# A change to a kernel

A Trainium2 kernel in Tile. Each change is traced through the code before it is run; then its result is given, and at the end why.

## The inputs

From the reference program:

~~~python
kernel_name = 'mk_decoder_postln_d1_seqx_r4_25ef60'
~~~

The reference program's inputs, by name, type and shape:

~~~text
x: float32 [32, 256, 256]
ctx_1024: float32 [32, 256, 256]
L0_attn_W_in: float32 [1024, 256]
L0_attn_b_in: float32 [1024]
L0_attn_conv_w: float32 [512, 1, 3]
L0_attn_conv_b: float32 [512]
L0_attn_W_x: float32 [96, 512]
L0_attn_W_dt: float32 [512, 64]
L0_attn_b_dt: float32 [512]
L0_attn_A_log: float32 [512, 16]
L0_attn_W_out: float32 [256, 512]
L0_attn_b_out: float32 [256]
L0_xattn_w_q: float32 [256, 256]
L0_xattn_b_q: float32 [256]
L0_xattn_w_k: float32 [256, 256]
L0_xattn_b_k: float32 [256]
L0_xattn_w_v: float32 [256, 256]
L0_xattn_b_v: float32 [256]
L0_xattn_w_o: float32 [256, 256]
L0_xattn_b_o: float32 [256]
L0_ffn_w1: float32 [8, 256, 704]
L0_ffn_w3: float32 [8, 256, 704]
L0_ffn_w2: float32 [8, 704, 256]
~~~

## The kernel

This version passes the check below. Lines that stand in the diff are not repeated here, as marked.

~~~python
from contextlib import ExitStack
import concourse.bass as bass
import concourse.tile as tile
from concourse import mybir
from concourse.masks import make_identity
from concourse._compat import with_exitstack
F32 = mybir.dt.float32
AF = mybir.ActivationFunctionType
ALU = mybir.AluOpType
AX = mybir.AxisListType
PSUM = bass.MemoryType.PSUM
DRAM = bass.MemoryType.DRAM
P = 128
B, L, D = 32, 256, 256
DI, NS, DTR = 512, 16, 64
NDC = DI // P
CHUNK = 64
NL = 8
DL = 16
NQ = NS // NL
GB = 2
STRIP = DL * GB
# ... lines 23 to 34 stand in the diff
    nc = tc.nc
    cpool = ctx.enter_context(tc.tile_pool(name="const", bufs=1))
    dram = ctx.enter_context(tc.tile_pool(name="dram", bufs=1, space=DRAM))
    ident = cpool.tile([P, P], F32, name="ident")
    make_identity(nc, ident)
    power = cpool.tile([P, 2, 1], F32, name="power")
    nc.gpsimd.memset(power, -0.5)
    x2d = dram.tile([B, L, D], F32, name="x2d")
    def layernorm(pool, tiles):
        n = len(tiles)
        mv = pool.tile([P, n, 2], F32, tag="ln_mv", name="ln_mv")
        for i, t in enumerate(tiles):
            st = pool.tile([P, 6], F32, tag="ln_st", name="ln_st")
# ... lines 48 to 59 stand in the diff
                t, t, AF.Identity, bias=off[:, i, :], scale=rstd[:, i, :]
            )
    with ExitStack() as ph:
        ph.enter_context(tc.manual_schedule())
        wp = ph.enter_context(tc.tile_pool(name="w", bufs=1))
        keep = ph.enter_context(tc.tile_pool(name="keep", bufs=1))
# ... lines 66 to 78 stand in the diff
            nc.sync.dma_start(xs[b], a["x"][b].rearrange("(t p) d -> p t d", p=P))
        def load_ctx(b):
            cts[b] = unit2.tile([P, 2, L], F32, tag="ctxT", name=f"ctxT_{b}")
            nc.sync.dma_start(cts[b], a["ctxT"][b].rearrange("(k p) t -> p k t", p=P))
        load_x(0)
        def weight(name, rows, cols):
            t = wp.tile([P, rows // P, cols], F32, name=name)
            nc.sync.dma_start(t, a[name].rearrange("(k p) c -> p k c", p=P))
            return t
        def column(name, cols):
            t = wp.tile([P, cols], F32, name=name)
            nc.sync.dma_start(t, a[name])
            return t
        def row(name):
            t = wp.tile([P, D], F32, name=name)
            nc.sync.dma_start(t, a[name].partition_broadcast(P))
            return t
        w_in = weight("w_in", D, 2 * DI)
        b_in = column("b_in", 2 * NDC)
        conv_w = column("conv_w", NDC * 3)
        conv_b = column("conv_b", NDC)
        w_x = weight("w_x", DI, DTR + 2 * NS)
        w_dt = wp.tile([DTR, DI], F32, name="w_dt")
        nc.sync.dma_start(w_dt, a["w_dt"])
        b_dt = column("b_dt", NDC)
        a_neg = wp.tile([P, NJ, GB, NDC * NQ], F32, name="a_neg")
        src = a["a_log"].rearrange("(j r g) (k n) -> j g k r n", r=DL, g=GB, n=NL)
        for k in range(NDC * NQ):
            for j in range(NJ):
                for g in range(GB):
                    nc.sync.dma_start(a_neg[:, j, g, k : k + 1], src[j, g, k].unsqueeze(2))
        nc.scalar.activation(a_neg, a_neg, AF.Exp)
        nc.vector.tensor_scalar_mul(a_neg, a_neg, -1.0)
        b_out = row("b_out")
        w_k = weight("w_k", D, NG * P)
        b_k = column("b_k", NG)
        w_v = weight("w_v", D, D)
        w_out = weight("w_out", DI, D)
        w_q = weight("w_q", D, NG * P)
# ... lines 118 to 124 stand in the diff
        taps = keep.tile([P, NDC * 3, P], F32, name="taps")
        for i in range(NDC * 3):
            nc.vector.tensor_scalar_mul(taps[:, i, :], ident, conv_w[:, i : i + 1])
        das = []
        for i in range(3):
            t = keep.tile([P, GB, NQ, L], F32, name=f"da_{i}")
            nc.gpsimd.memset(t, 0.0)
            das.append(t)
        sel_y = keep.tile([P, GB, STRIP], F32, name="sel_y")
        nc.gpsimd.memset(sel_y, 0.0)
        for g in range(GB):
            at = sel_y[:, g].rearrange("p (r g) -> p g r", g=GB)[:, g]
            nc.gpsimd.memset(at, 1.0)
            for base, sign in ((0, 1), (NL - 1, -1)):
                nc.gpsimd.affine_select(
                    out=at,
                    in_=at,
                    compare_op=ALU.is_ge,
                    fill=0.0,
                    base=base,
                    pattern=[[-sign * NL, DL]],
                    channel_multiplier=sign,
                )
        sel_b = keep.tile([DTR + NS, NQ, P], F32, name="sel_b")
        nc.gpsimd.memset(sel_b, 0.0)
        nc.gpsimd.affine_select(
            out=sel_b.rearrange("k q (r n) -> k q r n", n=NL),
            in_=sel_b.rearrange("k q (r n) -> k q r n", n=NL),
            compare_op=ALU.not_equal,
            fill=1.0,
            base=-DTR,
            pattern=[[-NL, NQ], [0, DL], [-1, NL]],
            channel_multiplier=1,
        )
        v = keep.tile([P, 2, H, 32], F32, name="v")
        nc.gpsimd.memset(v, 0.0)
# ... lines 161 to 166 stand in the diff
        nc.vector.tensor_copy(bv, b_v.to_broadcast([P, 2, P]))
        ps = bank("ps_bv")
        for k in range(2):
            nc.tensor.matmul(ps[:, :D], bv[:, k, :], w_o[:, k, :], start=(k == 0), stop=(k == 1))
        nc.vector.tensor_tensor(b_o, ps[:, :D], b_o, ALU.add)
        def transposes(src):
            ps = bank("ps_tr").rearrange("p (k t n) -> p k t n", k=2, t=2)
            for k in range(2):
                for t in range(2):
                    nc.tensor.transpose(ps[:, k, t, :], src[:, t, k * P : (k + 1) * P], ident)
            return ps.rearrange("p k t n -> p k (t n)")
        def product(name, lefts, rights, halves=2):
            ps = bank(name).rearrange("p (j n) -> p j n", j=2)
            for j in range(halves):
                terms = list(zip(lefts(j), rights(j)))
                for k, (l, r) in enumerate(terms):
                    nc.tensor.matmul(
                        ps[:, j, :], l, r, start=(k == 0), stop=(k == len(terms) - 1)
                    )
# ... lines 186 to 198 stand in the diff
                    "ps_in",
                    lambda j: [
                        w_in[:, k, (2 * m2 + j) * P : (2 * m2 + j + 1) * P] for k in range(2)
# ... lines 202 to 213 stand in the diff
            sress[b] = sres
            for c in range(NDC):
                m = NDC + c
# ... lines 217 to 222 stand in the diff
                    lambda j: [taps[:, 3 * (2 * c2 + j) + k, :] for k in range(3)],
                    lambda j: [xpad[:, 2 * c2 + j, k : k + L] for k in range(3)],
                )
# ... lines 226 to 238 stand in the diff
                nc.tensor.matmul(
                    ps[:R], w_x[:, k, :], u[:, k, :], start=(k == 0), stop=(k == NDC - 1)
                )
# ... lines 242 to 251 stand in the diff
                    lambda j: [w_dt[:, (2 * c2 + j) * P : (2 * c2 + j + 1) * P]],
                    lambda j: [xp[:DTR]],
                )
                for c2 in range(2)
# ... lines 256 to 278 stand in the diff
            nc.sync.dma_start(dds[b][1].rearrange("(c p) t -> p c t", p=P), u)
            load_c(b)
        loads, c_bcs, b_bcs, das_of, bus, hs = {}, {}, {}, {}, {}, {}
        def load_step(i):
            b, k = divmod(i, NBLK)
            t = ldp.tile([P, 2, GB, L], F32, tag="ld", name=f"ld_{b}_{k}")
            for s in range(2):
                src = dds[b][s, k * STRIP : (k + 1) * STRIP].rearrange("(r g) t -> r (g t)", g=GB)
                nc.sync.dma_start(
                    t[:, s].rearrange("p g t -> p (g t)"),
                    src.unsqueeze(1).to_broadcast([DL, NL, GB * L]),
                )
            loads[i] = t
        def load_c(b):
            t = unit2.tile([P, NQ, L], F32, tag="c_bc", name=f"c_bc_{b}")
            for q in range(NQ):
                src = bcds[b][q * NL : (q + 1) * NL]
                nc.sync.dma_start(t[:, q], src.unsqueeze(0).to_broadcast([DL, NL, L]))
            c_bcs[b] = t
        def spread_b(b):
            t = ps_bu.tile([P, NQ, L], F32, tag="b_bc", name=f"b_bc_{b}")
            xp = xps.pop(b)
            for q in range(NQ):
                nc.tensor.matmul(
                    t[:, q, :], sel_b[:, q, :], xp[: DTR + NS], start=True, stop=True
                )
            b_bcs[b] = t
        def decay(i):
            k = i % NBLK
            c, j = k // NJ, k % NJ
            da = das_of[i] = das[i % len(das)]
            for g in range(GB):
                for q in range(NQ):
                    nc.scalar.activation(
                        da[:, g, q].rearrange("p (k t) -> p k t", t=CHUNK)[:, :, 1:],
                        loads[i][:, 0, g].rearrange("p (k t) -> p k t", t=CHUNK)[:, :, 1:],
                        AF.Exp,
                        scale=a_neg[:, j, g, c * NQ + q : c * NQ + q + 1],
                    )
        def inject(i):
            bu = bus[i] = ps_bu.tile([P, GB, NQ, L], F32, tag="bu", name="bu")
            nc.vector.tensor_tensor(
                bu,
                loads.pop(i)[:, 1].unsqueeze(2).to_broadcast([P, GB, NQ, L]),
                b_bcs[i // NBLK].unsqueeze(1).to_broadcast([P, GB, NQ, L]),
                ALU.mult,
            )
        def recur(i):
            h = hs[i] = hp.tile([P, GB, NQ, L], F32, tag="h", name="h")
            nc.vector.tensor_tensor_scan(
                h.rearrange("p g q t -> p (g q t)"),
                das_of.pop(i).rearrange("p g q t -> p (g q t)"),
                bus.pop(i).rearrange("p g q t -> p (g q t)"),
                0.0,
                op0=ALU.mult,
                op1=ALU.add,
            )
        def weigh(i):
            c_bc = c_bcs[i // NBLK].unsqueeze(1).to_broadcast([P, GB, NQ, L])
            nc.gpsimd.tensor_tensor(hs[i], hs[i], c_bc, ALU.mult)
        def reduce(i):
            y = bank("y")[:, :L]
            for g in range(GB):
                for q in range(NQ):
                    for j in range(NJ):
                        nc.tensor.matmul(
                            y[32 * j : 32 * j + 32, :],
                            sel_y[:, g, :],
                            hs[i - NJ + 1 + j][:, g, q, :],
                            start=(g == 0 and q == 0),
                            stop=(g == GB - 1 and q == NQ - 1),
                            tile_position=(0, 32 * j),
                            skip_group_check=True,
                        )
            for j in range(NJ):
                del hs[i - j]
            return y
        def gate(i, y):
            b, c = i // NBLK, i % NBLK // NJ
            if c == 0:
                ygs[b] = unit1.tile([P, NDC, L], F32, tag="yg", name=f"yg_{b}")
            nc.vector.tensor_tensor(ygs[b][:, c, :], y, sress[b][:, c, :], ALU.mult)
# ... lines 361 to 366 stand in the diff
                lambda t: [w_out[:, k, :] for k in range(NDC)],
            )
            def project(w, src, g2):
                return product(
                    "ps_qk",
                    lambda j: [w[:, k, (2 * g2 + j) * P : (2 * g2 + j + 1) * P] for k in range(2)],
                    lambda j: [src[:, k, :] for k in range(2)],
                )
            def biased(dst, bias, pss):
                for g in range(NG):
                    nc.scalar.activation(
                        dst[:, g, :], pss[g // 2][:, g % 2], AF.Identity, bias=bias[:, g : g + 1]
                    )
            pss = [project(w_k, ctxT, g2) for g2 in range(2)]
# ... lines 381 to 411 stand in the diff
                for t in range(2):
                    for j in range(4):
                        r = 32 * j
                        nc.tensor.matmul(
                            ss[j][:, t, :],
                            left[r : r + 32, g, t * P : (t + 1) * P],
                            right[r : r + 32, g, :],
                            start=True,
                            stop=True,
# ... lines 421 to 431 stand in the diff
                for j in range(2):
                    for t in range(2):
                        nc.tensor.transpose(ps[:, j, t, :], mpad[:, t, 2 * g2 + j, :], ident)
                pss.append(ps)
            yield
            for g2, ps in enumerate(pss):
                q2 = qT[:, 2 * g2 : 2 * g2 + 2, :]
# ... lines 439 to 456 stand in the diff
                            stop=(k == 1),
# ... lines 458 to 473 stand in the diff
                nc.vector.reciprocal(rec, o[:, :, :, DK : DK + 1])
                nc.vector.tensor_tensor(
                    att[:, :, g2 * HH : (g2 + 1) * HH, :],
                    o[:, :, :, :DK],
# ... lines 478 to 547 stand in the diff
                load_ctx(b)
                spread_b(b)
            if i + AHEAD < STEPS:
                load_step(i + AHEAD)
            if i + 2 < STEPS:
                decay(i + 2)
# ... lines 554 to 675 stand in the diff
        p = np.zeros((H, 32) + w.shape[1:], w.dtype)
        p[:, :DK] = w.reshape((H, DK) + w.shape[1:])
        return p
    def columns(v):
        v = v.reshape(-1, P, int(np.prod(v.shape[1:], dtype=int)))
        return v.transpose(1, 0, 2).reshape(P, -1)
    b_k = heads(i["L0_xattn_b_k"])
    b_k[:, DK] = 1.0
    return {
        "x": i["x"],
        "ctxT": i["ctx_1024"].transpose(0, 2, 1),
        "w_in": i["L0_attn_W_in"].T,
        "b_in": columns(i["L0_attn_b_in"]),
        "conv_w": columns(i["L0_attn_conv_w"]),
        "conv_b": columns(i["L0_attn_conv_b"]),
        "w_x": i["L0_attn_W_x"].T,
        "w_dt": i["L0_attn_W_dt"].T,
        "b_dt": columns(i["L0_attn_b_dt"]),
        "a_log": columns(i["L0_attn_A_log"]),
        "w_out": i["L0_attn_W_out"].T,
        "b_out": i["L0_attn_b_out"],
        "w_q": heads(i["L0_xattn_w_q"]).reshape(NG * P, D).T,
        "b_q": columns(heads(i["L0_xattn_b_q"]).reshape(-1)),
        "w_k": heads(i["L0_xattn_w_k"]).reshape(NG * P, D).T,
        "b_k": columns(b_k.reshape(-1)),
        "w_v": i["L0_xattn_w_v"].T,
        "b_v": i["L0_xattn_b_v"],
        "w_o": i["L0_xattn_w_o"].T,
        "b_o": i["L0_xattn_b_o"],
        "w1": i["L0_ffn_w1"],
        "w3": i["L0_ffn_w3"],
        "w2": i["L0_ffn_w2"],
    }
def kernel(**inputs):
    import numpy as np
    import concourse.bacc as bacc
    from concourse.bass_utils import run_bass_kernel_spmd
    nc = bacc.Bacc("TRN2", target_bir_lowering=False, num_devices=1)
    arrays, aps = {}, {}
    for name, v in _laid_out({k: np.asarray(v) for k, v in inputs.items()}).items():
        v = np.ascontiguousarray(v)
        arrays[f"in_{name}"] = v
        aps[name] = nc.dram_tensor(
            f"in_{name}", v.shape, mybir.dt.from_np(v.dtype), kind="ExternalInput"
        ).ap()
    out = nc.dram_tensor("out", (B, L, D), F32, kind="ExternalOutput").ap()
    with tile.TileContext(nc) as tc:
        decoder_kernel(tc, aps, out)
    r = run_bass_kernel_spmd(nc, [arrays], core_ids=[0])
    return r.results[0]["out"]
~~~

## The check

Each version is built for the chip and then run in the instruction-level simulator with its race detector on. The run must end, and the outputs must be finite and agree with the reference within bounds. A version can fail by a data race, a semaphore race, a deadlock, NaN or inf, wrong values, a read of memory that it has not written, or a refusal by the build. The simulator fills memory that was never written with NaN and refuses most reads of bytes that still belong to an earlier tile. Tile gives a tile its slot at its first write; tiles of one tag take their slots in the order in which the code first writes them, while other ready work may be reordered; a deadlock over slots is found when the kernel is built. The race detector takes semaphore waits and drains, with what follows from them, as order. Queue order serves between TensorE's matmuls and transposes, except in the row-tile case below; on another engine it does not order a compute instruction's write after an earlier compute instruction's read, whatever the distance. It also counts as data races, when nothing orders them, two engines on one PSUM bank and 32-partition quadrant, reads included; two matmuls from different row tiles of one tiling mode into one bank and quadrant; and two Pool instructions in which different Q7 cores both read or both write the same 16 partitions, the cores being counted from each operand's start partition. A wait on an engine's compute instruction covers its earlier compute instructions. Most reads of SBUF or PSUM bytes last written under another tensor's name are refused, padding included.

## Change 1, to the kernel above

~~~diff
--- before.py
+++ after.py
@@ -23,12 +23,17 @@
 NBLK = DI // STRIP
 NJ = P // STRIP
 STEPS = B * NBLK
-AHEAD = 5
+AHEAD = 4
+HBUFS = 6
+RING = 5
 H, DK = 16, 16
 NG = 4
 E, FF = 8, 704
 NFC = 6
 CT = L // E
+GE = P // CT
+UNITS = B // GE * (E // 2)
+LAG = 6
 EPS = 1e-5
 @with_exitstack
 def decoder_kernel(ctx: ExitStack, tc: tile.TileContext, a: dict, out: bass.AP):
@@ -48,12 +53,14 @@
             nc.vector.bn_stats(st, t)
             nc.vector.bn_aggr(mv[:, i, :], st)
         yield
+        yield
         rstd = pool.tile([P, n, 1], F32, tag="ln_rstd", name="ln_rstd")
         nc.gpsimd.tensor_scalar_add(rstd, mv[:, :, 1:2], EPS)
         nc.gpsimd.tensor_tensor(rstd, rstd, power[:, :n, :], ALU.pow)
         off = pool.tile([P, n, 1], F32, tag="ln_off", name="ln_off")
         nc.gpsimd.tensor_tensor(off, mv[:, :, 0:1], rstd, ALU.mult)
         nc.gpsimd.tensor_scalar_mul(off, off, -1.0)
+        yield
         yield
         for i, t in enumerate(tiles):
             nc.scalar.activation(
@@ -66,13 +73,15 @@
         unit1 = ph.enter_context(tc.tile_pool(name="unit1", bufs=1))
         unit2 = ph.enter_context(tc.tile_pool(name="unit2", bufs=2))
         unit3 = ph.enter_context(tc.tile_pool(name="unit3", bufs=3))
-        esp = ph.enter_context(tc.tile_pool(name="esp", bufs=6))
+        esp = ph.enter_context(tc.tile_pool(name="esp", bufs=4))
+        halves = ph.enter_context(tc.tile_pool(name="halves", bufs=2))
+        fw = ph.enter_context(tc.tile_pool(name="fw", bufs=3))
         ldp = ph.enter_context(tc.tile_pool(name="ldp", bufs=AHEAD + 1))
-        hp = ph.enter_context(tc.tile_pool(name="hp", bufs=7))
+        hp = ph.enter_context(tc.tile_pool(name="hp", bufs=HBUFS))
         small = ph.enter_context(tc.tile_pool(name="small", bufs=4))
         bcd = ph.enter_context(tc.tile_pool(name="bcd", bufs=2, space=DRAM))
         ps_bu = ph.enter_context(tc.tile_pool(name="ps_bu", bufs=1, space=PSUM))
-        ps_mm = ph.enter_context(tc.tile_pool(name="ps_mm", bufs=5, space=PSUM))
+        ps_mm = ph.enter_context(tc.tile_pool(name="ps_mm", bufs=RING, space=PSUM))
         xs, cts = {}, {}
         def load_x(b):
             xs[b] = unit3.tile([P, 2, D], F32, tag="x", name=f"x_{b}")
@@ -118,7 +127,7 @@
         b_q = column("b_q", NG)
         w_o = weight("w_o", D, D)
         b_o = row("b_o")
-        b_v = column_v = wp.tile([P, 2, 1], F32, name="b_v")
+        b_v = wp.tile([P, 2, 1], F32, name="b_v")
         nc.sync.dma_start(b_v, a["b_v"].rearrange("(k p o) -> p k o", p=P, o=1))
         xpad = keep.tile([P, NDC, L + 2], F32, name="xpad")
         nc.gpsimd.memset(xpad[:, :, :2], 0.0)
@@ -161,6 +170,15 @@
         nc.gpsimd.memset(v[:, :, :, DK : DK + 1], 1.0)
         mpad = keep.tile([P, 2, NG, P], F32, name="mpad")
         nc.gpsimd.memset(mpad, 0.0)
+        live = 0
+        def take(n):
+            nonlocal live
+            while live + n > RING:
+                yield
+            live += n
+        def done(n):
+            nonlocal live
+            live -= n
         def bank(name):
             return ps_mm.tile([P, 2 * L], F32, tag="mm", name=name)
         bv = unit1.tile([P, 2, P], F32, tag="xT", name="bv")
@@ -186,13 +204,12 @@
             return ps
         xps, dds, sress, bcds, ygs = {}, {}, {}, {}, {}
         def pre(b):
+            yield from take(1)
             ps = transposes(xs[b])
             yield
             xT = unit1.tile([P, 2, L], F32, tag="xT", name=f"xT_{b}")
             nc.scalar.copy(xT, ps)
-            nc.gpsimd.tensor_tensor(
-                xs[b], xs[b], b_out.unsqueeze(1).to_broadcast([P, 2, D]), ALU.add
-            )
+            done(1)
             yield
             def project(m2):
                 return product(
@@ -202,12 +219,18 @@
                     ],
                     lambda j: [xT[:, k, :] for k in range(2)],
                 )
+            yield from take(2)
             pss = [project(m2) for m2 in range(2)]
             yield
+            nc.gpsimd.tensor_tensor(
+                xs[b], xs[b], b_out.unsqueeze(1).to_broadcast([P, 2, D]), ALU.add
+            )
             for c in range(NDC):
                 nc.scalar.activation(
                     xpad[:, c, 2:], pss[c // 2][:, c % 2], AF.Identity, bias=b_in[:, c : c + 1]
                 )
+            done(2)
+            yield from take(2)
             pss = [project(m2) for m2 in range(2, 4)]
             yield
             sres = unit2.tile([P, NDC, L], F32, tag="sres", name=f"sres_{b}")
@@ -217,6 +240,8 @@
                 nc.scalar.activation(
                     sres[:, c, :], pss[c // 2][:, c % 2], AF.Identity, bias=b_in[:, m : m + 1]
                 )
+            done(2)
+            yield from take(2)
             pss = [
                 product(
                     "ps_conv",
@@ -226,13 +251,16 @@
                 for c2 in range(2)
             ]
             yield
+            expert_step(True)
             nc.scalar.activation(sres, sres, AF.Silu)
             u = unit1.tile([P, NDC, L], F32, tag="u", name=f"u_{b}")
             for c in range(NDC):
                 nc.scalar.activation(
                     u[:, c, :], pss[c // 2][:, c % 2], AF.Silu, bias=conv_b[:, c : c + 1]
                 )
-            yield
+            done(2)
+            yield
+            yield from take(1)
             ps = bank("ps_x")[:, :L]
             R = DTR + 2 * NS
             for k in range(NDC):
@@ -242,10 +270,12 @@
             yield
             xp = unit2.tile([P, L], F32, tag="xp", name=f"xp_{b}")
             nc.scalar.copy(xp[:R], ps[:R])
+            done(1)
             xps[b] = xp
             bcds[b] = bcd.tile([NS, L], F32, tag="bcd", name=f"bcd_{b}")
             nc.sync.dma_start(bcds[b], xp[DTR + NS : R])
             yield
+            yield from take(2)
             pss = [
                 product(
                     "ps_dt",
@@ -256,23 +286,28 @@
             ]
             yield
             z = unit1.tile([P, NDC, L], F32, tag="delta", name=f"delta_{b}")
-            e = unit1.tile([P, NDC, L], F32, tag="e", name=f"ez_{b}")
-            for dst, f in ((e, AF.Abs), (z, AF.Relu)):
-                for c in range(NDC):
+            es = [halves.tile([P, 2, L], F32, tag="e", name=f"ez_{b}") for _ in range(2)]
+            for c in range(NDC):
+                for dst, f in ((es[c // 2][:, c % 2, :], AF.Abs), (z[:, c, :], AF.Relu)):
                     nc.scalar.activation(
-                        dst[:, c, :], pss[c // 2][:, c % 2], f, bias=b_dt[:, c : c + 1]
+                        dst, pss[c // 2][:, c % 2], f, bias=b_dt[:, c : c + 1]
                     )
-            yield
-            nc.scalar.activation(e, e, AF.Exp, scale=-1.0)
-            lw = unit1.tile([P, NDC, L], F32, tag="lw", name=f"lw_{b}")
-            nc.scalar.activation(lw, e, AF.Ln, bias=1.0)
-            yield
-            nc.gpsimd.tensor_tensor(z, z, lw, ALU.add)
-            nc.gpsimd.tensor_scalar(lw, e, 1.0, -1.0, op0=ALU.add, op1=ALU.add)
-            yield
-            nc.gpsimd.tensor_tensor(e, e, lw, ALU.subtract)
-            nc.gpsimd.tensor_tensor(z, z, e, ALU.add)
-            yield
+            done(2)
+            yield
+            for e in es:
+                nc.scalar.activation(e, e, AF.Exp, scale=-1.0)
+            lws = [halves.tile([P, 2, L], F32, tag="lw", name=f"lw_{b}") for _ in range(2)]
+            for e, lw in zip(es, lws):
+                nc.scalar.activation(lw, e, AF.Ln, bias=1.0)
+            yield
+            yield
+            for c2, (e, lw) in enumerate(zip(es, lws)):
+                z2 = z[:, 2 * c2 : 2 * c2 + 2, :]
+                nc.gpsimd.tensor_tensor(z2, z2, lw, ALU.add)
+                nc.gpsimd.tensor_scalar(lw, e, 1.0, -1.0, op0=ALU.add, op1=ALU.add)
+                nc.gpsimd.tensor_tensor(e, e, lw, ALU.subtract)
+                nc.gpsimd.tensor_tensor(z2, z2, e, ALU.add)
+                yield
             dds[b] = bcd.tile([2, DI, L], F32, tag="dd", name=f"dd_{b}")
             nc.sync.dma_start(dds[b][0].rearrange("(c p) t -> p c t", p=P), z)
             nc.gpsimd.tensor_tensor(u, z, u, ALU.mult)
@@ -361,6 +396,7 @@
         def attn(b):
             yg = ygs.pop(b)
             ctxT = cts.pop(b)
+            yield from take(3)
             ps_out = product(
                 "ps_out",
                 lambda t: [yg[:, k, t * P : (t + 1) * P] for k in range(NDC)],
@@ -381,31 +417,44 @@
             yield
             x1 = unit1.tile([P, 2, D], F32, tag="x1", name=f"x1_{b}")
             nc.vector.tensor_tensor(x1, ps_out, xs.pop(b), ALU.add)
+            done(1)
             norm = layernorm(small, [x1[:, t, :] for t in range(2)])
             next(norm)
             kT = unit1.tile([P, NG, L], F32, tag="kT", name=f"kT_{b}")
             biased(kT, b_k, pss)
+            done(2)
             yield
             next(norm)
+            yield
+            next(norm)
+            yield
+            next(norm)
+            yield
+            next(norm, None)
+            yield from take(1)
             ps = product(
                 "ps_v",
                 lambda t: [ctxT[:, k, t * P : (t + 1) * P] for k in range(2)],
                 lambda t: [w_v[:, k, :] for k in range(2)],
             )
             yield
-            next(norm, None)
             nc.scalar.copy(v[:, :, :, :DK], ps.rearrange("p t (h d) -> p t h d", d=DK))
-            yield
+            done(1)
+            yield from take(1)
             ps = transposes(x1)
             yield
             x1T = unit1.tile([P, 2, L], F32, tag="x1T", name=f"x1T_{b}")
             nc.scalar.copy(x1T, ps)
-            nc.gpsimd.tensor_tensor(x1, x1, b_o.unsqueeze(1).to_broadcast([P, 2, D]), ALU.add)
-            yield
+            done(1)
+            yield
+            yield from take(2)
             pss = [project(w_q, x1T, g2) for g2 in range(2)]
             yield
             qT = unit1.tile([P, NG, L], F32, tag="qT", name=f"qT_{b}")
             biased(qT, b_q, pss)
+            done(2)
+            nc.gpsimd.tensor_tensor(x1, x1, b_o.unsqueeze(1).to_broadcast([P, 2, D]), ALU.add)
+            yield
             yield
             def scores(g, left, right):
                 ss = [bank("s").rearrange("p (t n) -> p t n", t=2) for _ in range(4)]
@@ -421,11 +470,14 @@
                         )
                 return ss
             for g in range(NG):
+                yield from take(4)
                 ss = scores(g, qT, kT)
                 yield
                 for j, s in enumerate(ss):
                     nc.vector.tensor_reduce(mpad[:, :, g, 32 * j + DK], s, AX.X, ALU.max)
-            yield
+                done(4)
+                yield
+            yield from take(2)
             pss = []
             for g2 in range(2):
                 ps = bank("ps_m").rearrange("p (j t n) -> p j t n", j=2, t=2)
@@ -439,18 +491,16 @@
                 nc.vector.tensor_tensor(
                     q2, q2, ps.rearrange("p j t n -> p j (t n)"), ALU.subtract
                 )
+            done(2)
             yield
             att = unit1.tile([P, 2, H, DK], F32, tag="att", name=f"att_{b}")
             HH = H // 2
-            oT = None
             def attend(g, ess):
-                nonlocal oT
-                if g % 2 == 0:
-                    oT = bank("ps_oT").rearrange("p (g n) -> p g n", g=2)
+                oT = bank("ps_oT")[:, :L]
                 for k in range(2):
                     for j in range(4):
                         nc.tensor.matmul(
-                            oT[32 * j : 32 * j + 32, g % 2, :],
+                            oT[32 * j : 32 * j + 32, :],
                             v[:, k, 4 * g + j, :],
                             ess[j][:, k, :],
                             start=(k == 0),
@@ -458,16 +508,16 @@
                             tile_position=(0, 32 * j),
                             skip_group_check=True,
                         )
-            def divide(g2, oT):
-                oS = unit1.tile([P, 2, L], F32, tag="oS", name="oS")
-                nc.scalar.copy(oS, oT)
-                yield
+                return oT
+            def divide(g2, oS):
+                yield from take(1)
                 ps = bank("ps_oB").rearrange("p (t j n) -> p t j n", t=2, j=2)
                 for t in range(2):
                     for j in range(2):
                         nc.tensor.transpose(
                             ps[:, t, j, :], oS[:, j, t * P : (t + 1) * P], ident
                         )
+                yield
                 yield
                 o = ps.rearrange("p t g (j c) -> p t (g j) c", c=32)
                 rec = small.tile([P, 2, HH, 1], F32, tag="rec", name="rec")
@@ -478,70 +528,212 @@
                     rec.to_broadcast([P, 2, HH, DK]),
                     ALU.mult,
                 )
-            last, div = None, iter(())
+                done(1)
+            last, oS = None, None
             for g in range(NG + 1):
+                yield from take((4 if g < NG else 0) + (1 if g else 0))
                 if g < NG:
                     ss = scores(g, kT, qT)
-                yield
-                next(div, None)
+                if g:
+                    oT = attend(g - 1, last)
+                yield
                 ess = []
                 if g < NG:
                     for s in ss:
                         es = esp.tile([P, 2, L], F32, tag="es", name="es")
                         nc.scalar.activation(es, s, AF.Exp, scale=1.0 / DK**0.5)
                         ess.append(es)
+                    done(4)
                 if last is not None:
-                    attend(g - 1, last)
-                    if g == 2:
-                        div = divide(0, oT)
+                    if g % 2:
+                        oS = unit1.tile([P, 2, L], F32, tag="x1T", name="oS")
+                    nc.scalar.copy(oS[:, (g - 1) % 2, :], oT)
+                    done(1)
                 last = ess
                 yield
-                next(div, None)
-            for _ in div:
-                pass
-            for _ in divide(1, oT):
-                yield
-            yield
+                if g and g % 2 == 0:
+                    yield from divide(g // 2 - 1, oS)
+                    yield
+            yield
+            yield from take(1)
             ps = transposes(att.rearrange("p t h d -> p t (h d)"))
             yield
-            aT = unit1.tile([P, 2, L], F32, tag="aT", name=f"aT_{b}")
+            aT = unit1.tile([P, 2, L], F32, tag="x1T", name=f"aT_{b}")
             nc.scalar.copy(aT, ps)
-            yield
+            done(1)
+            yield
+            yield from take(1)
             ps = product(
                 "ps_o",
                 lambda t: [aT[:, k, t * P : (t + 1) * P] for k in range(2)],
                 lambda t: [w_o[:, k, :] for k in range(2)],
             )
             yield
-            x2 = unit1.tile([P, 2, D], F32, tag="x2", name=f"x2_{b}")
-            nc.vector.tensor_tensor(x2, ps, x1, ALU.add)
-            for _ in layernorm(small, [x2[:, t, :] for t in range(2)]):
-                yield
-            yield
-            nc.sync.dma_start(x2d[b].rearrange("(t p) d -> p t d", p=P), x2)
+            yield
+            nc.vector.tensor_tensor(x1, ps, x1, ALU.add)
+            done(1)
+            for _ in layernorm(small, [x1[:, t, :] for t in range(2)]):
+                yield
+            yield
+            nc.sync.dma_start(x2d[b].rearrange("(t p) d -> p t d", p=P), x1)
+        FS = [(e, f) for e in range(2) for f in range(NFC - 1)] + [(e, NFC - 1) for e in range(2)]
+        FULL = len(FS) - 2
+        REST = FF - (NFC - 1) * P
+        w13s, w2s, xes = {}, {}, {}
+        def load_w13(u, which, e):
+            t = fw.tile([P, 2, FF], F32, tag="w13", name=f"{which}_{u}_{e}")
+            src = a[which][2 * (u % 4) + e].rearrange("(k p) f -> p k f", p=P)
+            nc.sync.dma_start(t, src)
+            w13s[u, which, e] = t
+        def load_w2(u, e):
+            t = unit1.tile([P, NFC, D], F32, tag="w2", name=f"w2_{u}_{e}")
+            src = a["w2"][2 * (u % 4) + e]
+            full = (NFC - 1) * P
+            nc.sync.dma_start(t[:, : NFC - 1, :], src[:full].rearrange("(k p) d -> p k d", p=P))
+            nc.sync.dma_start(t[:REST, NFC - 1, :], src[full:])
+            w2s[u, e] = t
+        def rows_of(t, u, e):
+            g, ee = u // 4, 2 * (u % 4) + e
+            return t[GE * g : GE * (g + 1), CT * ee : CT * (ee + 1), :]
+        def load_xe(u):
+            xes[u] = unit1.tile([P, 2, D], F32, tag="xe", name=f"xe_{u}")
+            for e in range(2):
+                nc.sync.dma_start(xes[u][:, e, :], rows_of(x2d, u, e))
+        def expert_loads(u):
+            load_xe(u)
+            load_w2(u, 0)
+        HOLD = object()
+        def expert_unit(u):
+            xe = xes.pop(u)
+            yield from take(1)
+            ps = bank("ps_xe").rearrange("p (k e n) -> p k e n", k=2, e=2)
+            for k in range(2):
+                for e in range(2):
+                    nc.tensor.transpose(ps[:, k, e, :], xe[:, e, k * P : (k + 1) * P], ident)
+            yield
+            x2T = unit1.tile([P, 2, 2, P], F32, tag="x2T", name=f"x2T_{u}")
+            nc.scalar.copy(x2T, ps)
+            done(1)
+            yield
+            def hidden(which, b):
+                ps = bank("ps_h").rearrange("p (i n) -> p i n", i=4)
+                for i in range(4):
+                    e, f = FS[4 * b + i]
+                    m = min(P, FF - f * P)
+                    for k in range(2):
+                        nc.tensor.matmul(
+                            ps[:m, i, :],
+                            w13s[u, which, e][:, k, f * P : f * P + m],
+                            x2T[:, k, e, :],
+                            start=(k == 0),
+                            stop=(k == 1),
+                        )
+                return ps
+            def parts(b):
+                if 4 * b + 4 <= FULL:
+                    return [(P, 0, 4)]
+                return [(P, 0, 2), (REST, 2, 4)]
+            h = unit1.tile([P, len(FS), P], F32, tag="h_ff", name=f"h_{u}")
+            for b in range(3):
+                yield from take(1)
+                ps = hidden("w1", b)
+                yield
+                for m, i, j in parts(b):
+                    nc.scalar.copy(h[:m, 4 * b + i : 4 * b + j, :], ps[:m, i:j, :])
+                done(1)
+                yield
+            load_w13(u, "w3", 1)
+            yield HOLD
+            nc.scalar.activation(h[:, :FULL, :], h[:, :FULL, :], AF.Silu)
+            nc.scalar.activation(h[:REST, FULL:, :], h[:REST, FULL:, :], AF.Silu)
+            yield
+            for b in range(3):
+                yield from take(1)
+                ps = hidden("w3", b)
+                yield
+                yield
+                for m, i, j in parts(b):
+                    at_ = h[:m, 4 * b + i : 4 * b + j, :]
+                    nc.vector.tensor_tensor(at_, at_, ps[:m, i:j, :], ALU.mult)
+                done(1)
+                if b == 1 and u + 1 < UNITS:
+                    load_w13(u + 1, "w1", 0)
+            yield from take(1)
+            po = bank("ps_down").rearrange("p (e n) -> p e n", e=2)
+            for e in range(2):
+                terms = [i for i in range(len(FS)) if FS[i][0] == e]
+                for i in terms:
+                    f = FS[i][1]
+                    m = min(P, FF - f * P)
+                    nc.tensor.matmul(
+                        po[:, e, :],
+                        h[:m, i, :],
+                        w2s[u, e][:m, f, :],
+                        start=(i == terms[0]),
+                        stop=(i == terms[-1]),
+                    )
+                yield
+                if e == 0:
+                    load_w2(u, 1)
+                    if u + 1 < UNITS:
+                        load_w13(u + 1, "w1", 1)
+                    yield
+            nc.vector.tensor_tensor(xe, po, xe, ALU.add)
+            done(1)
+            for _ in layernorm(small, [xe[:, e, :] for e in range(2)]):
+                yield
+            yield
+            for e in range(2):
+                nc.sync.dma_start(rows_of(out, u, e), xe[:, e, :])
+            if u + 1 < UNITS:
+                load_w13(u + 1, "w3", 0)
+                if (u + 1) % 4:
+                    expert_loads(u + 1)
+        unit, held = iter(()), False
+        def expert_step(on_hold=False):
+            nonlocal held
+            if held == on_hold:
+                held = next(unit, None) is HOLD
         def run(gen, n=1):
             for _ in range(n):
                 if next(gen, gen) is gen:
                     return
-        later = {}
-        def at(i, f):
-            later.setdefault(i, []).append(f)
+        def drain(gen):
+            tries = 0
+            for _ in gen:
+                tries += 1
+                assert tries < 1000, (live, i, [getattr(c, 'gi_frame', None) and c.gi_frame.f_lineno for c in (nxt, prev, sums, unit)])
+                for o in (nxt, prev, sums):
+                    if o is not gen:
+                        run(o)
+                if unit is not gen:
+                    expert_step()
         def summed(i):
+            yield
+            yield from take(1)
             y = reduce(i)
-            at(i + 3, lambda: gate(i, y))
+            yield
+            gate(i, y)
+            done(1)
         for _ in pre(0):
             pass
         for i in range(AHEAD):
             load_step(i)
         for i in range(2):
             decay(i)
-        nxt, prev = iter(()), iter(())
-        for i in range(STEPS + 4):
+        nxt, prev, sums = iter(()), iter(()), iter(())
+        for i in range(STEPS + 6):
             b, k = divmod(i, NBLK)
+            if k == 0:
+                drain(nxt)
+                nxt = iter(())
             if k == 0 and b < B:
-                for _ in nxt:
-                    pass
-                nxt = iter(())
+                u = b - LAG
+                if u >= 0:
+                    drain(unit)
+                    if u % 4 == 0:
+                        expert_loads(u)
+                    unit = expert_unit(u)
                 if b + 1 < B:
                     load_x(b + 1)
                     nxt = pre(b + 1)
@@ -554,122 +746,39 @@
             if i < STEPS:
                 inject(i)
             run(prev)
+            expert_step()
             if i < STEPS:
+                if len(hs) == HBUFS:
+                    drain(sums)
                 recur(i)
             run(nxt)
             run(prev)
             if i < STEPS:
                 weigh(i)
-            for f in later.pop(i, ()):
-                f()
+            run(sums)
             if i % NJ == NJ - 1 and i < STEPS:
-                at(i + 2, lambda i=i: summed(i))
-            run(prev if k % 2 else nxt)
-            if k == 3 and b:
-                for _ in prev:
-                    pass
+                drain(sums)
+                sums = summed(i)
+            if b == LAG - 1 and k == NBLK - 1:
+                for which, e in (("w1", 0), ("w1", 1), ("w3", 0)):
+                    load_w13(0, which, e)
+            expert_step()
+            run(prev)
+            if k % 2 == 0:
+                run(nxt)
+            if b + 1 == B and k == NBLK // 2:
+                expert_step(True)
+            if k == 5 and b:
+                drain(prev)
                 prev = attn(b - 1)
-        for _ in prev:
-            pass
-    with ExitStack() as ph:
-        f1 = ph.enter_context(tc.tile_pool(name="f1", bufs=2))
-        fh = ph.enter_context(tc.tile_pool(name="fh", bufs=2))
-        fe = ph.enter_context(tc.tile_pool(name="fe", bufs=4))
-        small = ph.enter_context(tc.tile_pool(name="fsmall", bufs=4))
-        ps_g = ph.enter_context(tc.tile_pool(name="ps_g", bufs=2, space=PSUM))
-        ps_o = ph.enter_context(tc.tile_pool(name="ps_o", bufs=2, space=PSUM))
-        ps_t = ph.enter_context(tc.tile_pool(name="ps_t", bufs=2, space=PSUM))
-        G = B // 4
-        TH = 512
-        loaded = {}
-        def load(e):
-            w1 = f1.tile([P, 2, FF], F32, tag="w1", name=f"w1_{e}")
-            nc.sync.dma_start(w1, a["w1"][e].rearrange("(k p) f -> p k f", p=P))
-            w3 = f1.tile([P, 2, FF], F32, tag="w3", name=f"w3_{e}")
-            nc.sync.dma_start(w3, a["w3"][e].rearrange("(k p) f -> p k f", p=P))
-            w2 = f1.tile([P, NFC, D], F32, tag="w2", name=f"w2_{e}")
-            full = (NFC - 1) * P
-            nc.sync.dma_start(
-                w2[:, : NFC - 1, :], a["w2"][e, :full].rearrange("(k p) d -> p k d", p=P)
-            )
-            nc.sync.dma_start(w2[: FF - full, NFC - 1, :], a["w2"][e, full:])
-            xe = f1.tile([P, G, D], F32, tag="xe", name=f"xe_{e}")
-            src = x2d.rearrange("(g j) t d -> j t g d", j=4)
-            for j in range(4):
-                nc.sync.dma_start(
-                    xe[CT * j : CT * (j + 1)], src[j, CT * e : CT * (e + 1)]
-                )
-            loaded[e] = (w1, w3, w2, xe)
-        def up(e, half, x2T):
-            w1, w3, w2, xe = loaded[e]
-            h = fh.tile([P, NFC, TH], F32, tag="h", name="h_ff")
-            cols = slice(half * TH, (half + 1) * TH)
-            for f in range(NFC):
-                m = min(P, FF - f * P)
-                pg = ps_g.tile([P, TH], F32, tag="pg", name="pg")
-                pu = ps_g.tile([P, TH], F32, tag="pu", name="pu")
-                for w, ps in ((w1, pg), (w3, pu)):
-                    for k in range(2):
-                        nc.tensor.matmul(
-                            ps[:m],
-                            w[:, k, f * P : f * P + m],
-                            x2T[:, k, cols],
-                            start=(k == 0),
-                            stop=(k == 1),
-                        )
-                sg = fe.tile([P, TH], F32, tag="sg", name="sg")
-                nc.scalar.activation(sg[:m], pg[:m], AF.Silu)
-                nc.vector.tensor_tensor(h[:m, f, :], sg[:m], pu[:m], ALU.mult)
-            return h
-        def down(e, half, h):
-            w1, w3, w2, xe = loaded[e]
-            for g2 in range(2):
-                ps = ps_o.tile([P, 2, D], F32, tag="po", name="po")
-                for j in range(2):
-                    t = 2 * g2 + j
-                    for f in range(NFC):
-                        m = min(P, FF - f * P)
-                        nc.tensor.matmul(
-                            ps[:, j, :],
-                            h[:m, f, t * P : (t + 1) * P],
-                            w2[:m, f, :],
-                            start=(f == 0),
-                            stop=(f == NFC - 1),
-                        )
-                g = 4 * half + 2 * g2
-                xo = fe.tile([P, 2, D], F32, tag="xo", name="xo")
-                nc.vector.tensor_tensor(xo, ps, xe[:, g : g + 2, :], ALU.add)
-                for _ in layernorm(small, [xo[:, j, :] for j in range(2)]):
-                    pass
-                dst = out.rearrange("(g j) t d -> j t g d", j=4)
-                for j in range(4):
-                    nc.sync.dma_start(
-                        dst[j, CT * e : CT * (e + 1), g : g + 2, :], xo[CT * j : CT * (j + 1)]
-                    )
-        load(0)
-        pending = None
-        for e in range(E):
-            xe = loaded[e][3]
-            x2T = f1.tile([P, 2, G * P], F32, tag="x2T", name=f"x2T_{e}")
-            for g2 in range(G // 2):
-                ps = ps_t.tile([P, 2, 2, P], F32, tag="pt", name="pt")
-                for k in range(2):
-                    for j in range(2):
-                        nc.tensor.transpose(
-                            ps[:, k, j, :], xe[:, 2 * g2 + j, k * P : (k + 1) * P], ident
-                        )
-                nc.scalar.copy(
-                    x2T[:, :, 2 * g2 * P : (2 * g2 + 2) * P],
-                    ps.rearrange("p k j n -> p k (j n)"),
-                )
-            for half in range(2):
-                h = up(e, half, x2T)
-                if pending is not None:
-                    down(*pending)
-                pending = (e, half, h)
-                if half == 0 and e + 1 < E:
-                    load(e + 1)
-        down(*pending)
+        drain(unit)
+        for u in range(B - LAG, UNITS):
+            if u == UNITS - 4:
+                drain(prev)
+            if u % 4 == 0:
+                expert_loads(u)
+            unit = expert_unit(u)
+            drain(unit)
 def _laid_out(i):
     import numpy as np
     def heads(w):
~~~

### Trace

1. Hunks in order.
 - Constants: AHEAD 5→4, HBUFS=6, RING=5, GE=4, UNITS=32, LAG=6.
 - `layernorm`: two extra yields.
 - Pools: esp 6→4, new `halves` (2) and `fw` (3), hp 7→6.
 - `take`/`done` count PSUM banks of tag `mm`.
 - `pre`: takes added, `e`/`lw` halved, `expert_step(True)`.
 - `attn`: takes, oT as one bank per g, oS and aT under tag `x1T`, x2 folded into x1.
 - `expert_unit`: FFN as a generator over w13, w2, xe, x2T, h_ff.
 - Main loop: `drain`, `sums`, attn started at k==5; the FFN phase is removed.

2. SBUF bytes per partition, 32-byte padding.
 - w 30720 (w_in 8192, w_x 1536, w_dt 2048, a_neg 256, two rows 2048, w_k, w_q and w_out 12288, w_v and w_o 4096, columns 256).
 - keep 32032 (xpad 4128, taps 6144, da 12288, sel 1280, v and mpad 8192); const 544.
 - unit1 45056: xT, x1, x1T, att, xe, x2T at 2048 each; u, delta, yg, kT, qT at 4096; w2 and h_ff at 6144.
 - unit2 18432, unit3 6144, esp 8192, halves 8192, fw 16896, ldp 20480, hp 24576, small 768.
 - Sum 212032. The Trainium skill gives about 208 KiB usable. It fits by about 800 bytes over the printed tags.

3. PSUM: `bu` is 4096 bytes, two banks; `b_bc` one; the ring five: eight of eight. The largest request is `take((4 if g < NG else 0) + (1 if g else 0))`, five, which RING allows.

4. Can generators wait on each other's banks? Each `take` is reached with none held by the same generator: `pre` calls `done` before each `take(2)`, attn `done(4)` before the next g and `done(1)` before `divide`, the unit `done(1)` before the next bank. HOLD comes after `done(1)`. No hold-and-wait remains, and `drain` steps the others. Each printed `done` follows the emitted reader, so at most five banks lack an emitted reader.

5. Names in closures: `drain` uses nxt, prev, sums, unit and i, all bound before its first call. During `pre(0)`, `expert_step(True)` finds held False and does nothing. If `drain(unit)` swallows HOLD or leaves held True, the next unit only starts later.

6. `h` ring: `len(hs) == HBUFS` forces `drain(sums)` before a seventh tile; `reduce` deletes four. At k=3 hs holds 4, at k=5 it holds 6, then reduce leaves 2. ldp: loads i..i+4 are five tiles in AHEAD+1=5 slots, and inject(i-1) comes before load i+4.

7. `yg`, unit1, one slot: does a gate of b write `yg_b` before attn(b-1) reads `yg_{b-1}`? For b=1: summed made at k=3 reduces at k=5. At k=6 attn(0)'s `take(3)` finds live 3 (y 1, dt 2) and yields. `run(nxt)` frees 2, the second `run(prev)` emits ps_out, then `run(sums)` gates. That order is good.

8. For b=2: attn needs 48 resumes and gets three per step, 48 from k=6 to k=5. One was lost in step 7; at b=1, k=14 `take(5)` meets the live y bank twice. At b=2, k=5, attn(0) is about three resumes short (rstd is issued; affine and store remain), so `drain(prev)` runs its body and `run(sums)` issues gate(35), first write of yg_2, before attn(1)'s ps_out, the last reader of yg_1. This inverts the trace order on a one-slot tag.

9. Is that a cycle? The gate on VectorE waits for ps_out on TensorE. ps_out needs yg_1's finished gates and one `mm` slot. At that point y35 holds one and dt two, the latter freed by ScalarE; the rest are free. Nothing ps_out needs lies behind gate(35) on VectorE, since attn(0)'s remainder has no VectorE or TensorE work. Release of yg_1 waits for its matmuls, so the bytes are safe too. No cycle shows on this trip.

10. A middle trip, b≥7, with a unit running: its w3 products on VectorE feed the down matmuls. A cycle would need the down matmuls or attn's `transposes(att)` to enter TensorE between gate and ps_out, while their VectorE source sits behind the gate. The unit does its w3 blocks and `po` in `drain(unit)` at the next k=0; ps_out comes at k=6. The risk stays open.

11. `dds[b+1]` before `load_step(i+4)` at k=12: `pre` has 15 resumes, ending near k=9 at 1.5 a step, with about three resumes spare. The drains add more. It holds on the trips run.

12. Expert weights, three w13 slots: w1_0, w1_1, w3_0; then w3_1 takes w1_0's slot after the w1 loop. Next w1_0 takes w1_1's, w1_1 takes w3_0's after all w3 matmuls, w3_0 takes w3_1's. Each load follows the old tile's last emitted read. `load_w2(u, 1)` follows the e=0 down matmuls.

13. FS has 12 entries, FULL=10. The third block reads rows :128 for two entries and :64 for two, so unwritten PSUM rows 64..127 and w2 rows beyond REST are not read. h is written over the same rows that the Silu and down matmuls use.

14. x2d: unit 4g loads at b=4g+6; attn(4g+3) is drained at k=5 of b=4g+5. For u=28, `if u == UNITS - 4: drain(prev)` stores batch 31 first; STEPS+6 steps reach k=5 of b=32, where attn(31) starts. The store shape [4,32,256] against [128,256] is the kind of regrouping `load_c` shows.

15. x1T reuse: x1T's last reader is the w_q product, before oS at g=1; `divide(0)` reads oS before the g=3 tile; aT comes after `divide(1)`. `tensor_tensor(x1, ps, x1)` has one PSUM input, which is legal. Pool's new operands are all SBUF. attend's column tiles write disjoint quadrants.

16. Weighing: no certain fault was found. The riskiest access is the early first write of `yg_b`, a possible deadlock, closed on the traced trip because ps_out needs nothing behind the gate. Space is tight but fits. The forecast is a pass, with deadlock as the main alternative.

Verdict before the run: it passes the check (chance of passing: 66 in 100).

### Result

The version passed the check.

## Why change 1 passed

A near version deadlocked:

~~~text
DeadlockException: Deadlock detected!
Tile xe_4_7278 (needed by I-7279, InstDMACopy from kernel.py::601) is waiting for a slot of tag 'xe' of pool 'unit1' (bufs=1); all of that tag's slots are held by xe_3_6613.
If the tiles on a line above must be live at the same time, raise bufs= for their tag or give some of them another tag.
  line 831, in kernel: with tile.TileContext(nc) as tc:
~~~

From that version to this one:

~~~diff
--- before.py
+++ after.py
@@ -731,7 +731,7 @@
                 u = b - LAG
                 if u >= 0:
+                    drain(unit)
                     if u % 4 == 0:
                         expert_loads(u)
-                    drain(unit)
                     unit = expert_unit(u)
                 if b + 1 < B:
~~~

The place where it could most easily have broken is the batch boundary in the main loop. Tag `xe` sits in `unit1` with one slot, and the end of a unit still uses its tile: `nc.vector.tensor_tensor(xe, po, xe, ALU.add)`, then the layernorm, then `nc.sync.dma_start(rows_of(out, u, e), xe[:, e, :])`. For u a multiple of 4 up to 24 the loader is the main loop (for u=28 the closing loop), because the unit's own tail loads only `if (u + 1) % 4`.

This version runs `drain(unit)` before `expert_loads(u)`, so every access to the old `xe` is emitted before the new tile's first write.

The near version had the two lines the other way round. Its message says that `xe_4_7278`, needed by `I-7279`, an `InstDMACopy`, waits for the slot held by `xe_3_6613`. The likely cycle, which the message does not spell out in full: the `xe_4` load stands on the sync queue ahead of unit 3's `out` stores, which must finish before the slot is released.

The rule comes from the message and the code: with one slot, and each engine's order fixed as written by `tc.manual_schedule()`, a new tile's load must not stand on a queue ahead of work that frees the old one. The single `w2` slot, loaded by the same call, gets the same protection.

On a chip. No chip run of this version is shown, and a pass in the simulator leaves that open.

The trace in hindsight. The forecast was right, but it did not rest on the deciding line. Step 14 came closest: it placed `expert_loads` for unit 4g at b=4g+6, yet it asked only about `x2d`, not about who still held the `xe` slot. Step 5 mentioned `drain(unit)` only for HOLD. Step 12 covered `w13` and `load_w2(u, 1)` but not `xe`.

The sums recount: 212032 bytes, about 800 spare, 48 resumes for attn, 15 for `pre`.

The pass settles steps 9 and 10 on `yg` as far as no deadlock being found; whether the inversion of step 8 occurred is not shown. Step 10's timing of the unit was an estimate. Space also fits, including the tags in left-out lines.

To carry over. When generators that share a one-slot tag are interleaved by hand, check at each place that loads the next tile that the generator holding the old one has already emitted its last read and store, above all where the load and those stores share a DMA queue.
